# GNN layer in raw Bass: on-chip edge compaction, pipelined edge tiles for neighbour corrections, then pipelined node pairs

A Trainium2 kernel in raw Bass, reviewed for correctness before it was run.

## The reference

~~~python
import numpy as np
import jax
import jax.numpy as jnp
def _softmax(x, axis=-1):
    return jax.nn.softmax(x, axis=axis)
def _gelu(x):
    return jax.nn.gelu(x, approximate=True)
def _silu(x):
    return jax.nn.silu(x)
def _sigmoid(x):
    return jax.nn.sigmoid(x)
def _layernorm(x, axis=-1, eps=1e-05):
    m = jnp.mean(x, axis=axis, keepdims=True)
    v = jnp.var(x, axis=axis, keepdims=True)
    return (x - m) / jnp.sqrt(v + eps)
def _scatter_add(tgt, idx, src, axis=0):
    return tgt.at[idx].add(src)
def _segment_sum(src, seg, n):
    return jax.ops.segment_sum(src, seg, n)
kernel_name = 'mk_gnn_resnorm_d1_gnn_r64_fb4d2c'
def setup_inputs(seed: int=0):
    np.random.seed(seed)
    _w = jnp.asarray
    def _rec_inputs():
        import jax
        import jax.numpy as jnp
        _gk = jax.random.key(seed)
        x = -8.776e-05 + 1 * jax.random.normal(jax.random.fold_in(_gk, 1), (50000, 512), jnp.float32)
        _s = jax.random.randint(jax.random.fold_in(_gk, 2), (6250,), 0, 50000, jnp.int32)
        _d = jax.random.randint(jax.random.fold_in(_gk, 3), (6250,), 0, 50000, jnp.int32)
        _loop = jnp.arange(50000, dtype=jnp.int32)
        src = jnp.concatenate([_s, _d, _loop])
        dst = jnp.concatenate([_d, _s, _loop])
        _o = jnp.argsort(dst, stable=True)
        src = src[_o]
        dst = dst[_o]
        return (x, src, dst)
    x, src, dst = _rec_inputs()
    def _L0_gnn_setup():
        import jax, jax.numpy as jnp
        import numpy as np
        N_NODES = 10000
        N_EDGES = 2500
        D_IN = 512
        D_OUT = 512
        key = jax.random.key(seed)
        k_x, k_e, k_wl, k_wr = jax.random.split(key, 4)
        x = jax.random.normal(k_x, (N_NODES, D_IN), dtype=jnp.float32)
        edge_index = jax.random.randint(k_e, (2, N_EDGES), 0, N_NODES, dtype=jnp.int64)
        scale = 1.0 / np.sqrt(D_IN)
        W_l = jax.random.normal(k_wl, (D_IN, D_OUT), dtype=jnp.float32) * scale
        W_r = jax.random.normal(k_wr, (D_IN, D_OUT), dtype=jnp.float32) * scale
        b = jnp.zeros((D_OUT,), dtype=jnp.float32)
        return {'x': x, 'edge_index': edge_index, 'W_l': W_l, 'W_r': W_r, 'b': b}
    _L0_gnn_all = _L0_gnn_setup()
    _L0_gnn_in = {k: v for k, v in _L0_gnn_all.items() if k in ('W_l', 'W_r', 'b')}
    del _L0_gnn_all
    return {'x': x, 'src': src, 'dst': dst, 'L0_gnn_W_l': _L0_gnn_in['W_l'], 'L0_gnn_W_r': _L0_gnn_in['W_r'], 'L0_gnn_b': _L0_gnn_in['b']}
def reference(x, src, dst, L0_gnn_W_l, L0_gnn_W_r, L0_gnn_b):
    import jax
    import jax.numpy as jnp
    def _L0_gnn_ref(x, edge_index, W_l, W_r, b):
        import jax, jax.numpy as jnp
        import numpy as np
        N_NODES = 10000
        N_EDGES = 2500
        D_IN = 512
        D_OUT = 512
        src = edge_index[0]
        dst = edge_index[1]
        n = x.shape[0]
        msg = x[src]
        agg = jax.ops.segment_sum(msg, dst, num_segments=n)
        deg = jax.ops.segment_sum(jnp.ones((src.shape[0],), x.dtype), dst, num_segments=n)
        mean = agg / jnp.maximum(deg, 1.0)[:, None]
        h = mean @ W_l + b + x @ W_r
        return h * jax.nn.sigmoid(h)
    edge_index = jnp.stack([src, dst])
    x = _layernorm(x + _L0_gnn_ref(x, edge_index, L0_gnn_W_l, L0_gnn_W_r, L0_gnn_b), axis=-1)
    return x
_drawn_inputs = setup_inputs
def setup_inputs(seed=0):
    import zlib
    import numpy as np
    out = dict(_drawn_inputs(seed))
    spreads = {'L0_gnn_b': (0.0, 0.1)}
    factors = {}
    for name, (base, spread) in spreads.items():
        noise = np.random.default_rng([zlib.crc32(name.encode()), seed]).standard_normal(out[name].shape)
        drawn = base * np.exp(spread * noise) if base else spread * noise
        out[name] = jnp.asarray(drawn.astype(out[name].dtype))
    for name, factor in factors.items():
        out[name] = (out[name] * factor).astype(out[name].dtype)
    return out
~~~

## The kernel

A first version; none has passed the check yet.

The kernel uses the sorted edge list, in which each node's self loop comes last, to compact the 12500 real edges on chip with binary left shifts. It sums `x[src]-x[dst]` per destination in 98 edge tiles, with a same-destination matrix on TensorE and a carry between tiles, and stores scaled correction rows. The 196 node pairs then compute `x @ (W_l+W_r)` in split float32r, add the gathered correction or the bias, and apply SiLU, residual and layer norm. Five hand-written engine streams run several tiles apart so that gathers, matmuls and vector work overlap.

~~~python
from contextlib import ExitStack
import concourse.bass as bass
from concourse import mybir
def gnn_layer(nc, x, src, dst, w_l, w_r, bias, out):
    f32, f32r, i32 = mybir.dt.float32, mybir.dt.float32r, mybir.dt.int32
    ALU = mybir.AluOpType
    ACT = mybir.ActivationFunctionType
    P = nc.NUM_PARTITIONS
    N, D = x.shape
    E = src.shape[0]
    R = E - N
    K = D // P
    EPS = 1e-5
    EDGE_ROWS, EDGE_TAIL = E // P, E % P
    CH = -(-(EDGE_ROWS + 1) // P)
    FULL = (CH - 1) * P
    COLS = CH * P
    ROW_BITS = P.bit_length() - 1
    BITS = (N - 1).bit_length()
    ET = -(-R // P)
    R_LAST = R - (ET - 1) * P
    NTILES = -(-N // P)
    N_LAST = N - (NTILES - 1) * P
    NP = -(-NTILES // 2)
    SKIP = 1 << 20
    assert NTILES % 2 == 1 and ET % 2 == 0 and NP % 4 == 0 and COLS <= 512
    assert BITS - ROW_BITS <= COLS.bit_length()
    corr = nc.dram_tensor("correction_rows", (ET * P, D), f32, kind="Internal").ap()
    src_rows = src.rearrange("(e a) -> e a", a=1)
    ctx = ExitStack()
    with ctx:
        def sb(name, shape, dt):
            return ctx.enter_context(nc.sbuf_tensor(name, shape, dt))
        def sem(name):
            return ctx.enter_context(nc.semaphore(name))
        eye3 = sb("eye3", [P, 3 * P], f32)
        eye = eye3[:, P:2 * P]
        ones = sb("ones", [P, P], f32)
        zeros = sb("zeros", [P, P], f32)
        minus_half = sb("minus_half", [P, 2], f32)
        bias_rows = sb("bias_rows", [P, D], f32)
        wl_raw = sb("wl_raw", [P, K, D], f32)
        wr_raw = sb("wr_raw", [P, K, D], f32)
        w_sum = sb("w_sum", [P, K, D], f32)
        ws_hi, ws_lo = sb("ws_hi", [P, K, D], f32r), sb("ws_lo", [P, K, D], f32r)
        wl_hi, wl_lo = sb("wl_hi", [P, K, D], f32r), sb("wl_lo", [P, K, D], f32r)
        X = sb("X", [P, 4, 2, D], f32)
        x_hi = [sb(f"x_hi{b}", [P, 2, K, P], f32r) for b in range(2)]
        x_lo = [sb(f"x_lo{b}", [P, 2, K, P], f32r) for b in range(2)]
        cor = [sb(f"cor{b}", [P, 2, D], f32) for b in range(4)]
        Z = sb("Z", [P, 2, 2, D], f32)
        O = sb("O", [P, 2, 2, D], f32)
        stats = sb("stats", [P, 2, 2, nc.vector.BN_STATS_DIM], f32)
        mv = sb("mv", [P, 2, 2, 2], f32)
        var_eps = sb("var_eps", [P, 2, 2], f32)
        rstd = sb("rstd", [P, 2, 2], f32)
        shift = sb("shift", [P, 2, 2], f32)
        node_idx = sb("node_idx", [P, NTILES + 1], i32)
        node_now = [sb(f"node_now{b}", [P, 2], i32) for b in range(4)]
        edge_idx = sb("edge_idx", [P, ET], i32)
        dst_idx = sb("dst_idx", [P, ET], i32)
        dst_f = sb("dst_f", [P, 1 + ET], f32)
        rdeg = sb("rdeg", [P, ET], f32)
        edge_now = [sb(f"edge_now{b}", [P, 1], i32) for b in range(2)]
        dst_now = [sb(f"dst_now{b}", [P, 1], i32) for b in range(2)]
        src_now = [sb(f"src_now{b}", [P, 1], i32) for b in range(2)]
        xs = [sb(f"xs{b}", [P, D], f32) for b in range(2)]
        xd = [sb(f"xd{b}", [P, D], f32) for b in range(2)]
        diff = [sb(f"diff{b}", [P, D], f32) for b in range(2)]
        dst_wide = [sb(f"dst_wide{b}", [P, P], f32) for b in range(2)]
        dst_row = sb("dst_row", [P, 2, 1 + P], f32)
        same = [sb(f"same{b}", [P, P], f32) for b in range(2)]
        goes_on = sb("goes_on", [P, 2, P], f32)
        sums = sb("sums", [P, 2, K, P], f32)
        s_hi = [sb(f"s_hi{b}", [P, K, P], f32r) for b in range(2)]
        s_lo = [sb(f"s_lo{b}", [P, K, P], f32r) for b in range(2)]
        c_out = sb("c_out", [P, 2, D], f32)
        Xi = X[:].bitcast(i32)
        rowed = [Xi[:, 2 * b:2 * b + 2].rearrange("p a t (c j) -> p (a t c) j", j=2 * P) for b in range(2)]
        assert 2 * CH * 2 * P <= 2 * 2 * D
        row_mask = sb("row_mask", [P, 2 * CH, 2 * P], i32)
        rowed_f = sb("rowed_f", [P, 2 * CH, 2 * P], f32)
        col = [cor[b][:].bitcast(i32) for b in range(2)]
        col_mask = cor[2][:].bitcast(i32)
        e_dst = cor[3][:, 0].bitcast(i32).rearrange("p (c j) -> p c j", j=P)
        e_next = cor[3][:, 1].bitcast(i32).rearrange("p (c j) -> p c j", j=P)
        e_pos = Z[:, 0, 0].bitcast(i32).rearrange("p (c j) -> p c j", j=P)
        e_other = Z[:, 0, 1].bitcast(i32).rearrange("p (c j) -> p c j", j=P)
        e_loop = Z[:, 1, 0].bitcast(i32).rearrange("p (c j) -> p c j", j=P)
        e_rank = Z[:, 1, 1].bitcast(i32).rearrange("p (c j) -> p c j", j=P)
        upto = O[:, 0, 0, 0:1 + NTILES]
        none = O[:, 0, 1, 0:NTILES]
        r_pos = O[:, 1, 0, 0:ET].bitcast(i32)
        dst_c = O[:, 1, 0, P:P + ET].bitcast(i32)
        t_dst = O[:, 1, 1, 0:1 + P]
        t_same = O[:, 1, 1, P + 16:P + 16 + P]
        t_run = sums[:, 0, 0]
        t_whole = sums[:, 0, 1]
        t_count = sums[:, 0, 2]
        t_rdeg = sums[:, 0, 3]
        row_ends = sb("row_ends", [1, 3, P], f32)
        pT = [ctx.enter_context(nc.psum_tensor(f"pT{b}", [P, 2, D], f32)) for b in range(2)]
        pH = [ctx.enter_context(nc.psum_tensor(f"pH{b}", [P, 2, D], f32)) for b in range(2)]
        pads_zero, edges_in, bias_in, weights_in = sem("pads_zero"), sem("edges_in"), sem("bias_in"), sem("weights_in")
        eye_clear, consts, pos_made = sem("eye_clear"), sem("consts"), sem("pos_made")
        w_summed, w_rounded, w_split = sem("w_summed"), sem("w_rounded"), sem("w_split")
        dve_step, rows_moved, merged = sem("dve_step"), sem("rows_moved"), sem("merged")
        dst_padded, dst_ready, dst_found = sem("dst_padded"), sem("dst_ready"), sem("dst_found")
        upto_ready, before_ready = sem("upto_ready"), sem("before_ready")
        t_ready, t_scanned, ends_ready, ends_copied = sem("t_ready"), sem("t_scanned"), sem("ends_ready"), sem("ends_copied")
        carry_ready, carry_col, t_deg, rdeg_ps, rdeg_ready = (sem("carry_ready"), sem("carry_col"), sem("t_deg"),
                                                             sem("rdeg_ps"), sem("rdeg_ready"))
        idx_ready = sem("idx_ready")
        gate = sem("gate")
        now_copied = sem("now_copied")
        src_in = [sem(f"src_in{b}") for b in range(2)]
        xs_in = [sem(f"xs_in{b}") for b in range(2)]
        xd_in = [sem(f"xd_in{b}") for b in range(2)]
        wide_made, row_made, row_kept, sames_made, diff_made = (sem("wide_made"), sem("row_made"), sem("row_kept"),
                                                               sem("sames_made"), sem("diff_made"))
        summed, sums_made, s_hi_made, s_lo_made, c_product, c_made = (sem("summed"), sem("sums_made"),
                                                                     sem("s_hi_made"), sem("s_lo_made"),
                                                                     sem("c_product"), sem("c_made"))
        c_stored = [sem(f"c_stored{b}") for b in range(2)]
        x_in = [sem(f"x_in{b}") for b in range(4)]
        cor_in = [sem(f"cor_in{b}") for b in range(4)]
        transposed, hi_made, lo_made, product, z_made, silu_made = (sem("transposed"), sem("hi_made"), sem("lo_made"),
                                                                   sem("product"), sem("z_made"), sem("silu_made"))
        u_made, stats_made, mv_made, eps_added, rstd_made, shift_made, normed = (
            sem("u_made"), sem("stats_made"), sem("mv_made"), sem("eps_added"), sem("rstd_made"),
            sem("shift_made"), sem("normed"))
        cor_reset = sem("cor_reset")
        stored = [sem(f"stored{b}") for b in range(2)]
        block = ctx.enter_context(nc.Block())
        def fixed(v):
            return isinstance(v, int)
        def wait(eng, s, v):
            if not fixed(v) or v > 0:
                eng.wait_ge(s, v)
        def steps(eng, n, unroll, head, tail, step):
            rounds = n // unroll
            for q in range(head):
                for u in range(unroll):
                    step(q * unroll + u, q, u)
            with eng.Fori(head, rounds - tail) as q:
                for u in range(unroll):
                    step(q * unroll + u, q, u)
            for q in range(rounds - tail, rounds):
                for u in range(unroll):
                    step(q * unroll + u, q, u)
        def edge_steps(eng, step):
            steps(eng, ET, 2, 1, 2, step)
        def pair_steps(eng, step):
            steps(eng, NP, 4, 1, 1, step)
        def there(t, n):
            return not fixed(t) or 0 <= t < n
        def ring(q, u, off, unroll, n):
            return (u + off) % n, q * (unroll // n) + (u + off) // n
        def pair_shape(j):
            return (1, N_LAST) if fixed(j) and j == NP - 1 else (2, P)
        @block.sync
        def _(sp):
            sp.wait_ge(pads_zero, 2)
            for tile, first in ((e_dst, 0), (e_next, 1)):
                sp.dma_start(tile[:, 0:CH - 1], dst[first:first + FULL * P].rearrange("(c p j) -> p c j", p=P, j=P)
                             ).then_inc(edges_in, 16)
                rows = EDGE_ROWS - FULL
                sp.dma_start(tile[0:rows, CH - 1], dst[first + FULL * P:first + EDGE_ROWS * P]
                             .rearrange("(p j) -> p j", j=P)).then_inc(edges_in, 16)
                tail = EDGE_TAIL - first
                sp.dma_start(tile[rows:rows + 1, CH - 1, 0:tail], dst[first + EDGE_ROWS * P:E]
                             .rearrange("(p j) -> p j", p=1)).then_inc(edges_in, 16)
            sp.dma_start(wl_raw[:], w_l.rearrange("(k p) n -> p k n", p=P)).then_inc(weights_in, 16)
            sp.dma_start(wr_raw[:], w_r.rearrange("(k p) n -> p k n", p=P)).then_inc(weights_in, 16)
            sp.dma_start(bias_rows[:], bias.rearrange("(a n) -> a n", a=1).to_broadcast([P, D])).then_inc(bias_in, 16)
            def store_c(t, q, u):
                b = u % 2
                wait(sp, c_made, t + 1)
                sp.dma_start(corr[bass.ts(t, P), :], c_out[:, b]).then_inc(c_stored[b], 16)
            edge_steps(sp, store_c)
            sp.wait_ge(rows_moved, 1)
            def load_x(t, q, u):
                nt, rows = pair_shape(t)
                b, used = ring(q, u, 0, 4, 4)
                wait(sp, u_made, t - 3)
                if nt == 2:
                    sp.dma_start(X[:, b], x[bass.ts(t, 2 * P), :].rearrange("(a p) n -> p a n", p=P)
                                 ).then_inc(x_in[b], 16)
                else:
                    sp.dma_start(X[0:rows, b, 0], x[t * 2 * P:N, :]).then_inc(x_in[b], 16)
            def store_out(t, q, u):
                nt, rows = pair_shape(t)
                b = u % 2
                wait(sp, normed, t + 1)
                if nt == 2:
                    sp.dma_start(out[bass.ts(t, 2 * P), :].rearrange("(a p) n -> p a n", p=P), O[:, b]
                                 ).then_inc(stored[b], 16)
                else:
                    sp.dma_start(out[t * 2 * P:N, :], O[0:rows, b, 0]).then_inc(stored[b], 16)
            for t in range(3):
                load_x(t, 0, t)
            def move(t, q, u):
                if there(t + 3, NP):
                    load_x(t + 3, q + (u + 3) // 4, (u + 3) % 4)
                if there(t - 2, NP):
                    store_out(t - 2, q + (u - 2) // 4, (u - 2) % 4)
            pair_steps(sp, move)
            for t in (NP - 2, NP - 1):
                store_out(t, t // 4, t % 4)
            for b in range(2):
                sp.wait_ge(stored[b], 16 * (NP // 2))
        @block.gpsimd
        def _(pool):
            g = nc.gpsimd
            g.memset(e_dst[:, CH - 1], 0).then_inc(pads_zero, 1)
            g.memset(e_next[:, CH - 1], 0).then_inc(pads_zero, 1)
            g.iota(e_pos, [[P * P, CH], [1, P]], base=0, channel_multiplier=P).then_inc(pos_made, 1)
            g.iota(r_pos, [[P, ET]], base=0, channel_multiplier=1).then_inc(pos_made, 1)
            g.memset(eye3[:], 0.0).then_inc(eye_clear, 1)
            pool.wait_ge(eye_clear, 1)
            g.affine_select(out=eye3[:], in_=eye3[:], compare_op=ALU.not_equal, fill=1.0, base=P,
                            pattern=[[-1, 3 * P]], channel_multiplier=1).then_inc(consts, 1)
            g.memset(ones[:], 1.0).then_inc(consts, 1)
            g.memset(zeros[:], 0.0).then_inc(consts, 1)
            g.memset(minus_half[:], -0.5).then_inc(consts, 1)
            g.memset(dst_f[:, 0:1], -1.0).then_inc(consts, 1)
            pool.wait_ge(weights_in, 32)
            g.tensor_tensor(w_sum[:], wl_raw[:], wr_raw[:], ALU.add).then_inc(w_summed, 1)
            pool.wait_ge(w_rounded, 1)
            g.tensor_tensor(wl_lo[:], wl_raw[:], wl_hi[:].bitcast(f32), ALU.subtract).then_inc(w_split, 1)
            pool.wait_ge(w_rounded, 2)
            g.tensor_tensor(ws_lo[:], w_sum[:], ws_hi[:].bitcast(f32), ALU.subtract).then_inc(w_split, 1)
            pool.wait_ge(dst_ready, 1)
            g.affine_select(out=dst_c[:, ET - 1:ET], in_=dst_c[:, ET - 1:ET], compare_op=ALU.is_ge,
                            fill=float(N), base=R_LAST - 1, pattern=[[0, 1]], channel_multiplier=-1
                            ).then_inc(dst_padded, 1)
            def gather(out_, table, idx, rows, bound, s):
                g.indirect_dma_start(out=out_, out_offset=None, in_=table,
                                     in_offset=bass.IndirectOffsetOnAxis(ap=idx, axis=0),
                                     bounds_check=bound, oob_is_err=False).then_inc(s, 16)
            pool.wait_ge(dst_found, 1)
            def gather_xs(t, q, u):
                b, used = ring(q, u, 0, 2, 2)
                wait(pool, diff_made, t - 1)
                pool.wait_ge(src_in[b], 16 * (used + 1))
                pool.sem_inc(gate, 1)
                gather(xs[b][:], x, src_now[b][:, 0:1], P, N - 1, xs_in[b])
            def gather_edges(t, q, u):
                b, used = ring(q, u, 0, 2, 2)
                wait(pool, xs_in[b], 16 * used)
                wait(pool, xd_in[b], 16 * used)
                wait(pool, diff_made, t - 1)
                pool.sem_inc(gate, 1)
                g.tensor_copy(edge_now[b][:], edge_idx[:, bass.ds(t, 1)]).then_inc(now_copied, 1)
                g.tensor_copy(dst_now[b][:], dst_idx[:, bass.ds(t, 1)]).then_inc(now_copied, 1)
                pool.wait_ge(now_copied, 2 * t + 2)
                pool.sem_inc(gate, 1)
                gather(src_now[b][:], src_rows, edge_now[b][:, 0:1], P, E - 1, src_in[b])
                gather(xd[b][:], x, dst_now[b][:, 0:1], P, N - 1, xd_in[b])
                if there(t - 1, ET):
                    gather_xs(t - 1, q + (u - 1) // 2, (u - 1) % 2)
            edge_steps(pool, gather_edges)
            gather_xs(ET - 1, (ET - 1) // 2, (ET - 1) % 2)
            for b in range(2):
                pool.wait_ge(c_stored[b], 16 * (ET // 2))
            pool.wait_ge(idx_ready, 1)
            pool.wait_ge(bias_in, 16)
            wide_bias = bias_rows[:]
            def gather_cor(t, q, u):
                nt, rows = pair_shape(t)
                b, used = ring(q, u, 0, 4, 4)
                wait(pool, z_made, t - 3)
                if not fixed(t) or t > 3:
                    pool.sem_inc(gate, 1)
                g.tensor_copy(node_now[b][:, 0:nt], node_idx[:, bass.ds(2 * t, nt)]).then_inc(cor_reset, 1)
                for a in range(2):
                    g.tensor_scalar(cor[b][:, a], wide_bias, 1.0, 0.0, ALU.mult, ALU.add).then_inc(cor_reset, 1)
                pool.wait_ge(cor_reset, 3 * t + 3)
                pool.sem_inc(gate, 1)
                for a in range(nt):
                    gather(cor[b][0:rows, a], corr, node_now[b][0:rows, a:a + 1], rows, ET * P - 1, cor_in[b])
            def make_rstd(t, q, u):
                nt, rows = pair_shape(t)
                b = u % 2
                wait(pool, mv_made, 2 * t + 2)
                wait(pool, shift_made, t - 1)
                wait(pool, normed, t - 1)
                pool.sem_inc(gate, 1)
                g.tensor_scalar(var_eps[0:rows, b, 0:nt], mv[0:rows, b, 0:nt, 1], EPS, None, ALU.add
                                ).then_inc(eps_added, 1)
                pool.wait_ge(eps_added, t + 1)
                g.tensor_tensor(rstd[0:rows, b, 0:nt], var_eps[0:rows, b, 0:nt], minus_half[0:rows, 0:nt], ALU.pow
                                ).then_inc(rstd_made, 1)
            for t in range(2):
                gather_cor(t, 0, t)
            def serve(t, q, u):
                if there(t - 2, NP):
                    make_rstd(t - 2, q + (u - 2) // 4, (u - 2) % 4)
                if there(t + 2, NP):
                    gather_cor(t + 2, q + (u + 2) // 4, (u + 2) % 4)
            pair_steps(pool, serve)
            for t in (NP - 2, NP - 1):
                make_rstd(t, t // 4, t % 4)
        @block.tensor
        def _(pe):
            mm = nc.tensor.matmul
            pe.wait_ge(consts, 5)
            pe.wait_ge(rows_moved, 1)
            for a in range(2):
                bank = pT[0][:, a, :]
                for c in range(CH):
                    mm(bank[:, c * P:(c + 1) * P], rowed_f[:, a * CH + c, P:2 * P], eye, start=(c == 0), stop=False)
                for c in range(CH):
                    lo = 1 if c == 0 else 0
                    last = mm(bank[:, c * P - 1 + lo:(c + 1) * P - 1], rowed_f[:, a * CH + c, 0:P],
                              eye[:, lo:P], start=False, stop=(c == CH - 1))
            last.then_inc(merged, 1)
            pe.wait_ge(dst_found, 1)
            nc.tensor.transpose(pT[1][0:ET, 1, 0:P], dst_f[:, 1:1 + ET], eye)
            mm(pT[1][0:ET, 1, P:P + 1], dst_f[:, 0:ET], eye[:, P - 1:P], start=True, stop=True).then_inc(t_ready, 1)
            pe.wait_ge(upto_ready, 1)
            mm(pT[1][:, 0, 0:NTILES], eye3[:, P - 1:2 * P - 1], upto[:, 1:1 + NTILES], start=True, stop=False)
            mm(pT[1][:, 0, 0:NTILES], eye3[:, 2 * P - 1:3 * P - 1], upto[:, 0:NTILES], start=False, stop=True
               ).then_inc(before_ready, 1)
            pe.wait_ge(t_scanned, 1)
            mm(pH[0][0:1, 0, 0:ET], t_run[0:ET, P - 1:P], eye[0:ET, 0:ET], start=True, stop=True)
            mm(pH[0][0:1, 0, P:P + ET], t_whole[0:ET, P - 1:P], eye[0:ET, 0:ET], start=True, stop=True
               ).then_inc(ends_ready, 1)
            pe.wait_ge(carry_ready, 1)
            mm(pH[0][0:ET, 1, 0:1], row_ends[0:1, 2, 0:ET], ones[0:1, 0:1], start=True, stop=True
               ).then_inc(carry_col, 1)
            pe.wait_ge(t_deg, 1)
            nc.tensor.transpose(pH[1][:, 0, 0:ET], t_rdeg[0:ET, :], eye[0:ET, 0:ET]).then_inc(rdeg_ps, 1)
            def three(ps, hi, lo, w_hi, w_lo):
                terms = [(a, w, k) for a, w in ((hi, w_hi), (hi, w_lo), (lo, w_hi)) for k in range(K)]
                for n, (a, w, k) in enumerate(terms):
                    last = mm(ps, a[:, k], w[:, k], start=(n == 0), stop=(n == len(terms) - 1))
                return last
            def spread(t, q, u):
                b = u % 2
                wait(pe, wide_made, t + 1)
                wait(pe, row_kept, t - 1)
                wait(pe, sums_made, t - 1)
                nc.tensor.transpose(pT[b][:, 1, 0:P], dst_wide[b][:], eye).then_inc(row_made, 1)
            def combine(t, q, u):
                b = u % 2
                wait(pe, sames_made, 2 * t + 2)
                wait(pe, diff_made, t + 1)
                wait(pe, s_lo_made, t - 1)
                wait(pe, sums_made, t - 1)
                for k in range(K):
                    last = mm(pT[b][:, 0, k * P:(k + 1) * P], diff[b][:, k * P:(k + 1) * P], same[b][:],
                              start=True, stop=True)
                last.then_inc(summed, 1)
            for t in range(3):
                spread(t, 0, t)
            pe.wait_ge(rdeg_ready, 1)
            combine(0, 0, 0)
            pe.wait_ge(w_split, 2)
            def edge_tile(t, q, u):
                if there(t + 3, ET):
                    spread(t + 3, q + (u + 3) // 2, (u + 3) % 2)
                if there(t + 1, ET):
                    combine(t + 1, q + (u + 1) // 2, (u + 1) % 2)
                b = u % 2
                wait(pe, s_hi_made, t + 1)
                wait(pe, s_lo_made, t + 1)
                wait(pe, c_made, t - 1)
                three(pH[b][:, 0, :], s_hi[b], s_lo[b], wl_hi, wl_lo).then_inc(c_product, 1)
            edge_steps(pe, edge_tile)
            def transpose_x(t, q, u):
                nt, rows = pair_shape(t)
                b, used = ring(q, u, 0, 4, 4)
                pe.wait_ge(x_in[b], 16 * (used + 1))
                wait(pe, lo_made, t - 1)
                for a in range(nt):
                    for k in range(K):
                        last = nc.tensor.transpose(pT[u % 2][:, a, k * P:k * P + rows],
                                                   X[0:rows, b, a, k * P:(k + 1) * P], eye[0:rows, 0:rows])
                last.then_inc(transposed, 1)
            pe.wait_ge(c_made, ET)
            transpose_x(0, 0, 0)
            def node_pair(t, q, u):
                if there(t + 1, NP):
                    transpose_x(t + 1, q + (u + 1) // 4, (u + 1) % 4)
                nt, rows = pair_shape(t)
                b = u % 2
                wait(pe, hi_made, t + 1)
                wait(pe, lo_made, t + 1)
                wait(pe, z_made, t - 1)
                for a in range(nt):
                    last = three(pH[b][0:rows, a, :], x_hi[b][:, a, :, 0:rows], x_lo[b][:, a, :, 0:rows],
                                 ws_hi, ws_lo)
                last.then_inc(product, 1)
            pair_steps(pe, node_pair)
        @block.scalar
        def _(act):
            a_ = nc.scalar.activation
            act.preload_act_table_set("silu_and_others")
            act.wait_ge(weights_in, 32)
            a_(wl_hi[:], wl_raw[:], ACT.Copy).then_inc(w_rounded, 1)
            act.wait_ge(w_summed, 1)
            a_(ws_hi[:], w_sum[:], ACT.Copy).then_inc(w_rounded, 1)
            def widen(t, q, u):
                b = u % 2
                wait(act, row_made, t - 1)
                a_(dst_wide[b][:], dst_f[:, bass.ds(1 + t, 1)].to_broadcast([P, P]), ACT.Copy).then_inc(wide_made, 1)
            def keep_row(t, q, u):
                b = u % 2
                wait(act, row_made, t + 1)
                wait(act, sames_made, 2 * (t - 1))
                a_(dst_row[:, b, 1:1 + P], pT[b][:, 1, 0:P], ACT.Copy)
                if fixed(t) and t == 0:
                    a_(dst_row[:, b, 0:1], dst_f[:, 0:1], ACT.Copy).then_inc(row_kept, 1)
                else:
                    wait(act, row_kept, t)
                    a_(dst_row[:, b, 0:1], dst_row[:, 1 - b, P:1 + P], ACT.Copy).then_inc(row_kept, 1)
            def round_sums(t, q, u):
                b = u % 2
                wait(act, sums_made, t + 1)
                wait(act, c_product, t - 1)
                a_(s_hi[b][:], sums[:, b], ACT.Copy).then_inc(s_hi_made, 1)
            act.wait_ge(dst_found, 1)
            for t in range(4):
                widen(t, 0, t)
                if t < 3:
                    keep_row(t, 0, t)
            round_sums(0, 0, 0)
            def edge_tile(t, q, u):
                if there(t + 4, ET):
                    widen(t + 4, q + (u + 4) // 2, (u + 4) % 2)
                if there(t + 3, ET):
                    keep_row(t + 3, q + (u + 3) // 2, (u + 3) % 2)
                if there(t + 1, ET):
                    round_sums(t + 1, q + (u + 1) // 2, (u + 1) % 2)
            edge_steps(act, edge_tile)
            def round_x(t, q, u):
                nt, rows = pair_shape(t)
                b = u % 2
                wait(act, transposed, t + 1)
                wait(act, product, t - 1)
                a_(x_hi[b][:, 0:nt, :, 0:rows],
                   pT[b][:, 0:nt].rearrange("p a (k r) -> p a k r", k=K)[:, :, :, 0:rows], ACT.Copy).then_inc(hi_made, 1)
            def normalise(t, q, u):
                nt, rows = pair_shape(t)
                b, used = ring(q, u, 0, 4, 2)
                wait(act, shift_made, t + 1)
                wait(act, stored[b], 16 * used)
                for a in range(nt):
                    last = a_(O[0:rows, b, a], Z[0:rows, b, a], ACT.Identity, scale=rstd[0:rows, b, a:a + 1],
                              bias=shift[0:rows, b, a:a + 1])
                last.then_inc(normed, 1)
            def silu(t, q, u):
                nt, rows = pair_shape(t)
                b = u % 2
                wait(act, z_made, t + 1)
                a_(Z[0:rows, b, 0:nt], Z[0:rows, b, 0:nt], ACT.Silu).then_inc(silu_made, 1)
            round_x(0, 0, 0)
            def node_pair(t, q, u):
                if there(t + 1, NP):
                    round_x(t + 1, q + (u + 1) // 4, (u + 1) % 4)
                if there(t - 2, NP):
                    normalise(t - 2, q + (u - 2) // 4, (u - 2) % 4)
                if there(t - 1, NP):
                    silu(t - 1, q + (u - 1) // 4, (u - 1) % 4)
            pair_steps(act, node_pair)
            silu(NP - 1, (NP - 1) // 4, (NP - 1) % 4)
            for t in (NP - 2, NP - 1):
                normalise(t, t // 4, t % 4)
        @block.vector
        def _(dve):
            v = nc.vector
            done = [0]
            def then(ins):
                done[0] += 1
                ins.then_inc(dve_step, 1)
                dve.wait_ge(dve_step, done[0])
            v.memset(rowed[0], 0)
            then(v.memset(rowed[1], 0))
            dve.wait_ge(edges_in, 96)
            dve.wait_ge(pos_made, 2)
            v.tensor_tensor(e_rank, e_pos, e_dst, ALU.subtract)
            v.tensor_tensor(e_loop, e_dst, e_next, ALU.not_equal)
            then(v.tensor_tensor(e_other, e_dst, e_next, ALU.is_equal))
            v.tensor_tensor(rowed[0][:, 0:CH, P:], e_dst, e_other, ALU.mult)
            then(v.tensor_tensor(rowed[0][:, CH:, P:], e_rank, e_loop, ALU.mult))
            def move_left(out_, in_, mask, k, step, lo, hi, n):
                then(v.tensor_scalar(mask[:, :, lo:hi], in_[:, :, lo:hi], 31 - k, 31,
                                     ALU.logical_shift_left, ALU.arith_shift_right))
                then(v.scalar_tensor_tensor(out_[:, :, lo:hi], mask[:, :, lo:hi], -1, in_[:, :, lo:hi],
                                            ALU.bitwise_xor, ALU.bitwise_and))
                to = max(lo - step, 0)
                then(v.copy_predicated(out_[:, :, to:hi - step], mask[:, :, to + step:hi], in_[:, :, to + step:hi]))
            for k in range(ROW_BITS):
                move_left(rowed[(k + 1) % 2], rowed[k % 2], row_mask, k, 1 << k, P - (1 << k) + 1, 2 * P, None)
            then(v.tensor_copy(rowed_f[:], rowed[ROW_BITS % 2]))
            dve.sem_inc(rows_moved, 1)
            dve.wait_ge(merged, 1)
            then(v.tensor_copy(col[0], pT[0][:]))
            for k in range(ROW_BITS, BITS):
                n = k - ROW_BITS
                move_left(col[(n + 1) % 2], col[n % 2], col_mask, k, 1 << n, 0, COLS, None)
            found = col[(BITS - ROW_BITS) % 2]
            v.tensor_copy(dst_c, found[:, 0, 0:ET]).then_inc(dst_ready, 1)
            v.memset(upto[:, 0:1], 0.0)
            v.tensor_copy(upto[:, 1:1 + NTILES], found[:, 1, 0:NTILES]).then_inc(upto_ready, 1)
            dve.wait_ge(dst_padded, 1)
            then(v.tensor_tensor(edge_idx[:], dst_c, r_pos, ALU.add))
            v.tensor_scalar(edge_idx[:], edge_idx[:], E - 1.0, None, ALU.min)
            v.tensor_scalar(dst_idx[:], dst_c, N - 1.0, None, ALU.min)
            then(v.tensor_copy(dst_f[:, 1:1 + ET], dst_c))
            dve.sem_inc(dst_found, 1)
            dve.wait_ge(consts, 5)
            dve.wait_ge(t_ready, 1)
            v.tensor_copy(t_dst[0:ET, 1:1 + P], pT[1][0:ET, 1, 0:P])
            then(v.tensor_copy(t_dst[0:ET, 0:1], pT[1][0:ET, 1, P:P + 1]))
            then(v.tensor_tensor(t_same[0:ET], t_dst[0:ET, 1:1 + P], t_dst[0:ET, 0:P], ALU.is_equal))
            v.tensor_tensor_scan(t_run[0:ET], t_same[0:ET], ones[0:ET, :], 0.0, ALU.mult, ALU.add)
            v.tensor_tensor_scan(t_whole[0:ET], t_same[0:ET], zeros[0:ET, :], 1.0, ALU.mult, ALU.add
                                 ).then_inc(t_scanned, 1)
            dve.wait_ge(before_ready, 1)
            then(v.tensor_tensor(none, upto[:, 1:1 + NTILES], pT[1][:, 0, 0:NTILES], ALU.subtract))
            then(v.tensor_scalar(none, none, 0.0, float(SKIP), ALU.is_equal, ALU.mult))
            v.memset(node_idx[:, NTILES:NTILES + 1], SKIP)
            v.scalar_tensor_tensor(node_idx[:, 0:NTILES], upto[:, 1:1 + NTILES], -1.0, none, ALU.add, ALU.add
                                   ).then_inc(idx_ready, 1)
            dve.wait_ge(ends_ready, 1)
            v.memset(row_ends[0:1, 2, 0:1], 0.0)
            then(v.tensor_copy(row_ends[0:1, 0:2, 0:ET],
                               pH[0][0:1, 0, 0:2 * P].rearrange("p (a c) -> p a c", a=2)[:, :, 0:ET]))
            v.tensor_tensor_scan(row_ends[0:1, 2, 1:ET], row_ends[0:1, 1, 0:ET - 1], row_ends[0:1, 0, 0:ET - 1], 0.0,
                                 ALU.mult, ALU.add).then_inc(carry_ready, 1)
            dve.wait_ge(carry_col, 1)
            then(v.scalar_tensor_tensor(t_count[0:ET], t_whole[0:ET], pH[0][0:ET, 1, 0:1], t_run[0:ET],
                                        ALU.mult, ALU.add))
            then(v.tensor_scalar(t_count[0:ET], t_count[0:ET], 1.0, None, ALU.add))
            v.reciprocal(t_rdeg[0:ET], t_count[0:ET]).then_inc(t_deg, 1)
            dve.wait_ge(rdeg_ps, 1)
            then(v.tensor_copy(rdeg[:], pH[1][:, 0, 0:ET]))
            dve.sem_inc(rdeg_ready, 1)
            dve.wait_ge(bias_in, 16)
            def compare(t, q, u):
                b, used = ring(q, u, 0, 2, 2)
                wait(dve, row_kept, t + 1)
                wait(dve, summed, t - 1)
                v.tensor_scalar(same[b][:], dst_row[:, b, 1:1 + P], dst_f[:, bass.ds(1 + t, 1)], None, ALU.is_equal
                                ).then_inc(sames_made, 1)
                v.tensor_scalar(goes_on[:, b], dst_row[:, b, 1:1 + P], dst_row[:, b, 0:1], None, ALU.is_equal
                                ).then_inc(sames_made, 1)
                dve.wait_ge(xs_in[b], 16 * (used + 1))
                dve.wait_ge(xd_in[b], 16 * (used + 1))
                v.tensor_tensor(diff[b][:], xs[b][:], xd[b][:], ALU.subtract).then_inc(diff_made, 1)
            def carry(t, q, u):
                b = u % 2
                wait(dve, summed, t + 1)
                wait(dve, sums_made, t)
                wait(dve, s_lo_made, t)
                wait(dve, s_hi_made, t - 1)
                for k in range(K):
                    last = v.scalar_tensor_tensor(
                        sums[:, b, k], goes_on[:, b], zeros[:, 0:1] if fixed(t) and t == 0 else sums[:, 1 - b, k, P - 1:P],
                        pT[b][:, 0, k * P:(k + 1) * P], ALU.mult, ALU.add)
                last.then_inc(sums_made, 1)
                wait(dve, s_hi_made, t + 1)
                wait(dve, c_product, t - 1)
                v.tensor_tensor(s_lo[b][:], sums[:, b], s_hi[b][:].bitcast(f32), ALU.subtract).then_inc(s_lo_made, 1)
            def finish(t, q, u):
                b, used = ring(q, u, 0, 2, 2)
                wait(dve, c_product, t + 1)
                wait(dve, c_stored[b], 16 * used)
                v.scalar_tensor_tensor(c_out[:, b], pH[b][:, 0, :], rdeg[:, bass.ds(t, 1)], bias_rows[:],
                                       ALU.mult, ALU.add).then_inc(c_made, 1)
            compare(0, 0, 0)
            compare(1, 0, 1)
            carry(0, 0, 0)
            def edge_tile(t, q, u):
                if there(t - 1, ET):
                    finish(t - 1, q + (u - 1) // 2, (u - 1) % 2)
                if there(t + 1, ET):
                    carry(t + 1, q + (u + 1) // 2, (u + 1) % 2)
                if there(t + 2, ET):
                    compare(t + 2, q + (u + 2) // 2, (u + 2) % 2)
            edge_steps(dve, edge_tile)
            finish(ET - 1, (ET - 1) // 2, (ET - 1) % 2)
            def split_x(t, q, u):
                nt, rows = pair_shape(t)
                b = u % 2
                wait(dve, hi_made, t + 1)
                v.tensor_tensor(x_lo[b][:, 0:nt, :, 0:rows],
                                pT[b][:, 0:nt].rearrange("p a (k r) -> p a k r", k=K)[:, :, :, 0:rows],
                                x_hi[b][:, 0:nt, :, 0:rows].bitcast(f32), ALU.subtract).then_inc(lo_made, 1)
            def add_cor(t, q, u):
                nt, rows = pair_shape(t)
                b, used = ring(q, u, 0, 4, 4)
                wait(dve, product, t + 1)
                if nt == 2:
                    dve.wait_ge(cor_in[b], 32 * (used + 1))
                else:
                    dve.wait_ge(cor_in[b], 32 * used + 16)
                wait(dve, normed, t - 1)
                v.tensor_tensor(Z[0:rows, u % 2, 0:nt], pH[u % 2][0:rows, 0:nt], cor[b][0:rows, 0:nt], ALU.add
                                ).then_inc(z_made, 1)
            def residual(t, q, u):
                nt, rows = pair_shape(t)
                b = u % 4
                wait(dve, silu_made, t + 1)
                v.tensor_tensor(Z[0:rows, u % 2, 0:nt], Z[0:rows, u % 2, 0:nt], X[0:rows, b, 0:nt], ALU.add
                                ).then_inc(u_made, 1)
                wait(dve, u_made, t + 1)
                wait(dve, rstd_made, t - 1)
                for a in range(nt):
                    v.bn_stats(stats[0:rows, u % 2, a], Z[0:rows, u % 2, a]).then_inc(stats_made, 1)
                wait(dve, stats_made, 2 * t + nt)
                for a in range(nt):
                    v.bn_aggr(mv[0:rows, u % 2, a], stats[0:rows, u % 2, a]).then_inc(mv_made, 3 - nt)
            def make_shift(t, q, u):
                nt, rows = pair_shape(t)
                b = u % 2
                wait(dve, rstd_made, t + 1)
                wait(dve, normed, t - 1)
                v.scalar_tensor_tensor(shift[0:rows, b, 0:nt], mv[0:rows, b, 0:nt, 0], -1.0, rstd[0:rows, b, 0:nt],
                                       ALU.mult, ALU.mult).then_inc(shift_made, 1)
            split_x(0, 0, 0)
            def node_pair(t, q, u):
                if there(t - 2, NP):
                    make_shift(t - 2, q + (u - 2) // 4, (u - 2) % 4)
                if there(t - 1, NP):
                    add_cor(t - 1, q + (u - 1) // 4, (u - 1) % 4)
                if there(t + 1, NP):
                    split_x(t + 1, q + (u + 1) // 4, (u + 1) % 4)
                if there(t - 1, NP):
                    residual(t - 1, q + (u - 1) // 4, (u - 1) % 4)
            pair_steps(dve, node_pair)
            t = NP - 1
            add_cor(t, t // 4, t % 4)
            make_shift(t - 1, (t - 1) // 4, (t - 1) % 4)
            residual(t, t // 4, t % 4)
            make_shift(t, t // 4, t % 4)
_INS = ["x", "src", "dst", "L0_gnn_W_l", "L0_gnn_W_r", "L0_gnn_b"]
def kernel(**inputs):
    import numpy as _np
    import concourse.bacc as _bacc
    from concourse import mybir as _mybir
    from concourse.bass_utils import run_bass_kernel_spmd as _run
    nc = _bacc.Bacc("TRN2", target_bir_lowering=False, num_devices=1)
    arrays, args = {}, []
    for name in _INS:
        a = _np.ascontiguousarray(inputs[name])
        arrays[f"in_{name}"] = a
        args.append(nc.dram_tensor(f"in_{name}", a.shape, _mybir.dt.from_np(a.dtype), kind="ExternalInput").ap())
    shape = tuple(inputs["x"].shape)
    args.append(nc.dram_tensor("out_0", shape, _mybir.dt.float32, kind="ExternalOutput").ap())
    gnn_layer(nc, *args)
    r = _run(nc, [arrays], core_ids=[0])
    return r.results[0]["out_0"]
~~~

## The check

The check is the build for the chip, then a run in the instruction-level simulator with its race detector on. The run must end, and the outputs must be finite and agree with the reference within bounds. The ways it can end:

A. it passes
B. a data race: two accesses to the same memory (SBUF, PSUM or DRAM) that nothing orders, a PSUM bank conflict among them
C. a semaphore race: a wait that different increments can meet, or an increment or clear that is not ordered with a wait and can change what the wait sees
D. deadlock or hang: instructions wait on each other for ever, whether the build finds the cycle, the simulator stops, or the run times out
E. NaN or inf turns up in an output or on the way
F. wrong values: finite, but they differ from the reference by more than the check allows
G. a read of memory that was never written or still holds another tile's data, or an access out of bounds
H. the build refuses the kernel: no space, an operand or instruction that the hardware rules do not allow, or a check of the builder such as low-precision accumulation
I. the chip stops the program with an error

## The review, before the run

Sizes: E=62500, R=12500, CH=4, ET=98, NTILES=391, N_LAST=80, NP=196. The asserts hold. SBUF comes to roughly 178 KiB per partition, the four PSUM tensors fill exactly 8 banks, and about 73 semaphores are used.

**Preparation, found safe**
- `edges_in` gets six DMAs, so 96 matches. `pads_zero` orders the memsets before the loads. The padded `e_next` makes the last edge a loop.
- The low-bit moves keep `to + step == lo`, and cells below `lo` still hold the memset zero. Shifts do not decrease with position, so low-bit-first moves cannot collide.
- The merge uses one `start` per bank. The other column blocks find clear bits and overwrite, and the left halves then add.
- `consts` reaches 5. ACT's read of `dst_f[:, 0:1]` is ordered through PE's wait and `row_made`.
- The degree scan, the carry across rows and the `SKIP` index for nodes without real edges are right, and all values are exact in fp32.
- PE reuses the preparation's PSUM banks only after `t_scanned`, `carry_ready`, `t_deg` and, before `combine(0)`, `rdeg_ready`.

**Gathers, found safe**
- `src_now`, `edge_now`, `dst_now`, `xs` and `xd` are rewritten only after the previous user's completion. Each DMA semaphore has one slot's transfers in flight. `now_copied` at `2t+2` matches its increments.

**Edge pipeline on TensorE, the place that deserves the least trust**
PE runs `for t in range(3): spread(t, 0, t)`, then `pe.wait_ge(rdeg_ready, 1)`, then `combine(0, 0, 0)`. Inside `spread` stands `wait(pe, sums_made, t - 1)`. The values are:
- t=0: -1, skipped by `v > 0`.
- t=1: 0, skipped.
- t=2: 1, a real wait.

`sums_made` is incremented only in DVE's `carry`. `carry(0)` starts with `wait(dve, summed, t + 1)`, which is `summed >= 1`. `summed` is incremented only by the last matmul of `combine`, and the first `combine` lies behind `spread(2)` in PE's own stream.

So PE waits for `carry(0)`, `carry(0)` waits for `combine(0)`, and `combine(0)` waits for PE to pass `spread(2)`. No other increment of either semaphore exists.

The other engines then stop. ACT halts in `keep_row(2)` at `row_made >= 3`. Pool soon stops on `diff_made`, and SP waits for `c_made >= 1`.

The steady state has the same cycle. In `edge_tile(t)`, `spread(t + 3)` needs `sums_made >= t+2`, which is `carry(t+1)`. That needs `combine(t+1)`, issued after the spread in the same trip. A different prologue alone would not help.

The wait protects nothing here. `spread` writes `pT[b][:, 1]`, while `carry` reads `pT[b][:, 0]`, a different bank. The Trainium skill's PSUM page states that collisions go by bank and quadrant, so two banks of one tensor are independent. The reader of bank 1 is `keep_row`, already covered by `wait(pe, row_kept, t - 1)`. The same `sums_made` wait in `combine` is sound, because `combine(t)` rewrites the bank that `carry(t-2)` read.

**Later stages**
- Dynamic trips cover t=2 to 93, so `t+4` stays at or below 97 and `there` is safe.
- `finish` against `c_stored[b] >= 16*used` counts correctly.
- `mv_made` adds 2 per pair (`3 - nt` for the single tile). `stats_made` at `2t+nt` and `cor_in` at `32*used+16` fit the last odd tile.
- `X`, `Z`, `O` and `cor` reuse is guarded by `u_made`, `normed`, `stored` and `z_made`.
- The high/low float32r split drops only the low-by-low term.

Remaining doubt: the builder's or simulator's treatment of the integer shift and xor immediates, `affine_select` on int32 and the long merge group. Any of these could fail before the edge loop is reached.

Chances: A 2%, B 4%, C 1%, D 86%, E 1%, F 1%, G 1%, H 4%, I 0%.

Forecast: D

## The result

The version deadlocked.

~~~text
DeadlockException: Deadlock detected!
simulate(): machine quiescent with 12 timeline(s) still parked — deadlock:
  core 0 I-1495: parked on SemWait { wait: SyncWait { sync_type: semaphore, id: 137, ant_name: Some("row_made"), wait_mode: sem_ge_imm, wait_value: Some(3), wait_reg: None }, receive_overhead_ns: 4 }
  core 0 I-1897: parked on SemWait { wait: SyncWait { sync_type: semaphore, id: 141, ant_name: Some("summed"), wait_mode: sem_ge_imm, wait_value: Some(1), wait_reg: None }, receive_overhead_ns: 7 }
  core 0 I-1898: parked on DeviceAcquire { device: Engine { engine: DVE, component: WAIT_STAGE }, role: OTHER, parts: DeviceParts { mask: 65535, mode: 0 } }
  core 0 I-1899: parked on DeviceAcquire { device: Engine { engine: DVE, component: WAIT_STAGE }, role: OTHER, parts: DeviceParts { mask: 65535, mode: 0 } }
  core 0 I-1900: parked on DeviceAcquire { device: Engine { engine: DVE, component: WAIT_STAGE }, role: OTHER, parts: DeviceParts { mask: 65535, mode: 0 } }
  core 0 I-1902: parked on DeviceAcquire { device: Engine { engine: DVE, component: WAIT_STAGE }, role: OTHER, parts: DeviceParts { mask: 65535, mode: 0 } }
  core 0 I-1905: parked on DeviceAcquire { device: Engine { engine: DVE, component: WAIT_STAGE }, role: OTHER, parts: DeviceParts { mask: 65535, mode: 0 } }
  core 0 I-290: parked on SemWait { wait: SyncWait { sync_type: semaphore, id: 140, ant_name: Some("diff_made"), wait_mode: sem_ge_reg, wait_value: None, wait_reg: Some("Pool_tmp_287") }, receive_overhead_ns: 8 }
  core 0 I-63: parked on SemWait { wait: SyncWait { sync_type: semaphore, id: 146, ant_name: Some("c_made"), wait_mode: sem_ge_imm, wait_value: Some(1), wait_reg: None }, receive_overhead_ns: 0 }
  core 0 I-793: parked on DeviceAcquire { device: Engine { engine: PE, component: WAIT_STAGE }, role: OTHER, parts: DeviceParts { mask: 65535, mode: 0 } }
  core 0 I-793: parked on SemWait { wait: SyncWait { sync_type: semaphore, id: 142, ant_name: Some("sums_made"), wait_mode: sem_ge_imm, wait_value: Some(1), wait_reg: None }, receive_overhead_ns: 29 }
  core 0 I-796: parked on DeviceAcquire { device: Engine { engine: PE, component: WAIT_STAGE }, role: OTHER, parts: DeviceParts { mask: 65535, mode: 0 } }
  Core 0: DVE waits for PE, PE waits for DVE.
  The program has branches, so an instruction said to be still to come may never run.
  Core 0: DVE is stuck at I-1897 (TensorScalarPtr, kernel.py:560): summed (Sem141) is 0 and must be >= 1. PE I-800 (Matmult, kernel.py:352) would add 1, but comes 5 instructions after I-793, where PE is stuck; 7 more instructions would add to it.
[cut]
~~~

## The repair

A later version passed the same check. Against the failing version:

~~~diff
--- before.py
+++ after.py
@@ -111,7 +111,7 @@
         carry_ready, carry_col, t_deg, rdeg_ps, rdeg_ready = (sem("carry_ready"), sem("carry_col"), sem("t_deg"),
                                                              sem("rdeg_ps"), sem("rdeg_ready"))
         idx_ready = sem("idx_ready")
-        gate = sem("gate")
+        gate, dve_gate = sem("gate"), sem("dve_gate")
         now_copied = sem("now_copied")
         src_in = [sem(f"src_in{b}") for b in range(2)]
         xs_in = [sem(f"xs_in{b}") for b in range(2)]
@@ -340,7 +340,6 @@
                 b = u % 2
                 wait(pe, wide_made, t + 1)
                 wait(pe, row_kept, t - 1)
-                wait(pe, sums_made, t - 1)
                 nc.tensor.transpose(pT[b][:, 1, 0:P], dst_wide[b][:], eye).then_inc(row_made, 1)
             def combine(t, q, u):
                 b = u % 2
@@ -611,6 +610,7 @@
                 for a in range(nt):
                     v.bn_stats(stats[0:rows, u % 2, a], Z[0:rows, u % 2, a]).then_inc(stats_made, 1)
                 wait(dve, stats_made, 2 * t + nt)
+                dve.sem_inc(dve_gate, 1)
                 for a in range(nt):
                     v.bn_aggr(mv[0:rows, u % 2, a], stats[0:rows, u % 2, a]).then_inc(mv_made, 3 - nt)
             def make_shift(t, q, u):
~~~

## Which parts matter

Each of these was run through the same check:

- only the part of the repair at lines 114 to 114 (from `gate = sem("gate")`) of the failing version: deadlocked, as before
- only the part of the repair at lines 343 to 343 (from `wait(pe, sums_made, t - 1)`) of the failing version: passed the check

## Why

**The fault.** The cause is one wait in `spread`, on TensorE:

`wait(pe, sums_made, t - 1)`

After its preparation, PE's code order starts with:
1. `for t in range(3):` calling `spread(t, 0, t)`
2. `pe.wait_ge(rdeg_ready, 1)`
3. `combine(0, 0, 0)`

The helper `wait` skips constants that are not above zero. The thresholds are -1 for t=0, 0 for t=1 and 1 for t=2, so of these three only the third spread waits on `sums_made`, for the value 1.

After its own preparation, code order on DVE is `compare(0, 0, 0)`, `compare(1, 0, 1)`, `carry(0, 0, 0)`. The first line that acts in `carry(0)` is `wait(dve, summed, t + 1)`, that is `summed >= 1`. Only later in the same call does `last.then_inc(sums_made, 1)` run. No other line increments `sums_made`.

`summed` is incremented only in `combine`, and the first `combine` stands after `spread(2)` in PE's stream. So PE holds at `spread(2)` for DVE's `carry(0)`. DVE holds at `carry(0)` for PE's `combine(0)`, which PE cannot reach.

**The tool's message.** PE's I-793 is parked on `sums_made` with value 1. `combine(2)` has the same threshold, but it stands after `combine(0)`, and the tool reports `summed (Sem141) is 0`. The stuck wait is therefore the one in `spread(2)`. DVE's I-1897 is parked on `summed` with value 1, and the tool places the matmul that would raise it "5 instructions after I-793, where PE is stuck".

The rest follows from this. ACT waits for `row_made` 3, the increment that `spread(2)` would give to `keep_row(2)`. SP waits for `c_made` 1. Pool waits on `diff_made` with a register value, inside its dynamic loop.

The loop body has the same cycle. In `edge_tile(t)`, `spread(t + 3)` needs `sums_made >= t + 2`, which is `carry(t + 1)`. That needs `combine(t + 1)`, which the same trip issues after the spread. Reordering the prologue alone would not be enough (not run).

**The repair.** Deleting `wait(pe, sums_made, t - 1)` from `spread`, and nothing else, passed the check. That deletion is the whole cure.

It is a cure and does not hide a needed ordering. `spread` writes `pT[b][:, 1]`. In the edge phase the reader of that half is `keep_row`, still ordered by `wait(pe, row_kept, t - 1)`. `carry` reads `pT[b][:, 0]`. With D = 512 in fp32 each half is 2 KiB, one PSUM bank, so the two do not share a bank. The same wait in `combine`, which does rewrite bank 0, is kept. The run with the race detector agrees.

**Unrelated lines.** Declaring `dve_gate` alone deadlocked as before. The line `dve.sem_inc(dve_gate, 1)` is in `residual`, in the node phase. It was not run by itself, but the deletion passes without it. Nothing in the diff waits on `dve_gate`.

**Not settled.** The runs do not show what `dve_gate` is for. They also do not show whether the wait in `spread` could have been kept with a lower threshold. By the code, a lag of one more tile would break the cycle but protect nothing (not run).

## On a chip

It would hang a chip too: PE's matmuls and DVE's instructions each run in program order, and neither semaphore has another increment to release it. The Trainium skill's "Debugging Trainium Hangs" lists an unsatisfiable set of semaphore waits as a cause of kernel hangs, and the rest follows from the code; no chip run is shown.

## The review in hindsight

The review was right in both letter and cause. The deciding step was evaluating `wait(pe, sums_made, t - 1)` for t = 0, 1 and 2 instead of accepting its shape. That showed that "t=2: 1, a real wait" stands before the first `combine` in PE's own stream. It then looked for every increment of `sums_made` and `summed` and found one place for each, which closed the cycle.

Its side predictions match the printed waits: ACT at `row_made` 3, Pool on `diff_made`, SP at `c_made` 1. Its claim that "The wait protects nothing here" agrees with the passing run with that line alone removed.

The remaining doubts it listed were integer immediates, `affine_select` on int32 and the long merge group. The passing run shows that none of them fails the check. The statement that a different prologue alone would not help is sound by the code but was not run.

## What to carry to other kernels

When one engine runs a stage several tiles ahead, put the first few trip numbers into each of its waits. For each real threshold, check that its producer does not depend on something later in the same engine's stream. Do this for the prologue and again for one steady trip, since both can hold the same cycle.

Before keeping a reuse wait, name the bytes or bank it protects and the last accesses to them, reads and writes, on every engine. A wait copied to a write of another bank can add a cycle and guard nothing.
